# A change to a kernel

A Trainium2 kernel in raw Bass. Each change is traced through the code before it is run; then its result is given, and at the end why.

## The inputs

From the reference program:

~~~python
kernel_name = 'mk_gnn_resnorm_d4_gnn_r8_b9cd20'
~~~

The reference program's inputs, by name, type and shape:

~~~text
x: float32 [6250, 96]
src: int32 [106250]
dst: int32 [106250]
edge_attr_4: float32 [106250, 4]
edge_weight: float32 [106250]
L0_gnn_W1: float32 [96, 96]
L0_gnn_b1: float32 [96]
L0_gnn_W2: float32 [96, 96]
L0_gnn_b2: float32 [96]
L1_gnn_Wl1: float32 [96, 96]
L1_gnn_bl1: float32 [96]
L1_gnn_Wr1: float32 [96, 96]
L1_gnn_Wl2: float32 [96, 96]
L1_gnn_bl2: float32 [96]
L1_gnn_Wr2: float32 [96, 96]
L2_gnn_mlp_w: float32 [96, 192]
L2_gnn_mlp_b: float32 [96]
L3_gnn_W_node: float32 [96, 96]
L3_gnn_b_node: float32 [96]
L3_gnn_g_node: float32 [96]
L3_gnn_beta_node: float32 [96]
L3_gnn_W_edge: float32 [4, 96]
L3_gnn_b_edge: float32 [96]
L3_gnn_g_edge: float32 [96]
L3_gnn_beta_edge: float32 [96]
L3_gnn_W_msg: float32 [288, 96]
L3_gnn_b_msg: float32 [96]
L3_gnn_g_msg: float32 [96]
L3_gnn_beta_msg: float32 [96]
~~~

## The kernel

This version passes the check below. Parts that the changes do not touch are left out, as marked.

~~~python
import concourse.bass as bass
from concourse import mybir
from contextlib import ExitStack
def build(nc, x, pairs, edges, tails, mats_dram, rows_dram, bias_rows, cols, w_edge, out, N, E, F, FE):
    mats = list(mats_dram)
    fp32, bf16, fp16, i32 = mybir.dt.float32, mybir.dt.bfloat16, mybir.dt.float16, mybir.dt.int32
    ALU, ACT, AX = mybir.AluOpType, mybir.ActivationFunctionType, mybir.AxisListType
    P, U = 128, 8
    GE = P * U
    NG = -(-E // GE)
    NG += -NG % 4
    NT = NG * U
    FT, RT = E // P, E % P
    NPAD_E = NG * GE - E
    NB = -(-N // P)
    CB = 7
    assert NB % CB == 0 and F % 32 == 0 and F < P and RT
    NCH = NB // CB
    CW = CB * P
    NP = NB * P
    AW = NP + P
    MAXK = -(-N // P) + 1
# ... lines 23 to 28 stand in the diff
    KW = NB * WN
    EV = -(-VW // 4)
    assert N == NV * NVT * WN and NVT <= P and BW <= P and 2 * KW <= 512 and VW % 4 == 1 and E > P
# ... lines 32 to 38 left out
    with ctx:
        def sb(name, shape, dt=fp32):
            return ctx.enter_context(nc.sbuf_tensor(name, shape, dt))
        def pb(name, shape, dt=fp32):
            return ctx.enter_context(nc.psum_tensor(name, shape, dt))
# ... lines 44 to 50 stand in the diff
        ea6_dram = nc.dram_tensor("ea6_dram", (P, NG * 2 * KE), bf16, kind="Internal").ap()
        blocks_dram = nc.dram_tensor("blocks_dram", (NBLK, P, NB * P), bf16, kind="Internal").ap()
        parts_dram = nc.dram_tensor("parts_dram", (NP, 3 * F), bf16, kind="Internal").ap()
        idx_all = sb("idx_all", [P, NG, U], i32)
        dstrel = sb("dstrel", [P, NG, U])
        X = sb("X", [P, NB, F])
        TAB = sb("TAB", [P, NB, F])
# ... lines 58 to 69 left out
        ident = sb("ident", [P, P])
        identb = sb("identb", [P, P], bf16)
        iota0 = sb("iota0", [P, P])
        iotak = sb("iotak", [P, P])
        ones_row = sb("ones_row", [1, P])
# ... lines 75 to 77 left out
        base_row = sb("base_row", [1, NG])
        base_run = sb("base_run", [1, NG])
        basek_i = sb("basek_i", [1, NG], i32)
# ... lines 81 to 98 left out
        msq = sb("msq", [F, 1])
# ... lines 100 to 102 left out
        small = sb("small", [P, 64])
        work_all = sb("work_all", [P, 4 * CB * P])
        work = [work_all[:, i * CB * P:(i + 1) * CB * P] for i in range(4)]
        ARENA = 82272 // 4
# ... lines 107 to 140 left out
        second = Carve(0, 4 * ARENA)
        ea6 = second(NG * 2 * KE, bf16).rearrange("p (g c) -> p g c", c=2 * KE)
        w_all = second(NT).rearrange("p (g u) -> p g u", u=U)
        rows = [second(U * F).rearrange("p (u f) -> p u f", f=F) for i in range(4)]
# ... lines 145 to 151 stand in the diff
        srchot = [tail[:, t_at + i * 2 * P:t_at + (i + 1) * 2 * P].bitcast(bf16).rearrange("p (u n) -> p u n", n=P) for i in range(3)]
        t_at += 6 * P
        R = [tail[:, t_at:t_at + F], R1]
        t_at += F
        l_oh = tail[:, t_at:t_at + GE // 2].bitcast(bf16).rearrange("p (u n) -> p u n", n=P)
# ... lines 157 to 159 left out
        ps23 = pb("ps23", [P, 8, P])
        ps45 = pb("ps45", [P, 8, P])
        ps67 = pb("ps67", [P, 8, P])
# ... lines 163 to 171 left out
        def flat(ap):
            return ap.rearrange("p a b -> p (a b)")
        class Chain:
            def __init__(self, eng, semaphore, base, length):
                self.eng, self.sem, self.base, self.length, self.n = eng, semaphore, base, length, 0
            def __call__(self, ins):
                self.n += 1
                ins.then_inc(self.sem, 1)
                self.eng.wait_ge(self.sem, self.base + self.n)
            def done(self):
                assert self.n == self.length, (self.n, self.length)
# ... lines 183 to 186 left out
        tabf = TAB[:, :, :].rearrange("p b f -> p (b f)")
# ... lines 188 to 227 left out
        with nc.Block() as block:
            @block.vector
            def _(eng):
# ... lines 231 to 346 left out
            def _(eng):
# ... lines 348 to 358 left out
                eng.affine_select(out=ident[:, :], in_=ident[:, :], compare_op=ALU.not_equal, fill=1.0,
                                  base=0, pattern=[[-1, P]], channel_multiplier=1).then_inc(s_const, 1)
# ... lines 361 to 368 left out
                for sel, lo, hi in ((0, 0, 3 * CU), (1, 3 * CU, 5 * CU), (2, 5 * CU, 6 * CU)):
                    eng.affine_select(out=rowsel[:, sel:sel + 1], in_=rowsel[:, sel:sel + 1], compare_op=ALU.is_ge, fill=0.0,
                                      base=-lo, pattern=[[0, 1]], channel_multiplier=1).then_inc(s_sel, 1)
                    eng.wait_ge(s_sel, 2 * sel + 1)
                    eng.affine_select(out=rowsel[:, sel:sel + 1], in_=rowsel[:, sel:sel + 1], compare_op=ALU.is_ge, fill=0.0,
                                      base=hi - 1, pattern=[[0, 1]], channel_multiplier=-1).then_inc(s_sel, 1)
# ... lines 375 to 386 left out
            def _(eng):
# ... lines 388 to 414 left out
            def _(eng):
# ... lines 416 to 418 left out
                nc.tensor.transpose(ps01[0:NG, 4, :], gmax, ident[:, :]).then_inc(s_pe, 1)
                eng.wait_ge(s_dve, step["spread"])
                nc.tensor.matmul(ps23[:, 0, 0:NG], spread_in[0:NG, 0, :], ident[0:NG, 0:NG], start=True, stop=True)
                nc.tensor.matmul(ps23[:, 4, 0:NG], spread_in[0:NG, 1, :], ident[0:NG, 0:NG], start=True, stop=True).then_inc(s_pe, 1)
# ... lines 423 to 436 left out
                nc.tensor.matmul(ok_ps, ones_row[0:1, :], ok, start=True, stop=True).then_inc(s_pe, 1)
            @block.scalar
            def _(eng):
                eng.wait_ge(s_dve, step["first"])
                for v in range(NV):
                    if v:
                        eng.wait_ge(s_sign, v)
                    nc.scalar.activation(first_lt, first_f, ACT.Sign, bias=bound_lo[:, v:v + 1], scale=-1.0,
                                         accum_out=within[:, v:v + 1]).then_inc(s_sign, 1)
                eng.wait_ge(s_pad, 5)
                eng.wait_ge(s_ea, 32)
                for part, src4, after in ((0, ea_all, 0), (1, ea_rest, 1), (2, ea_rest, 2)):
                    if after:
                        eng.wait_ge(s_less, after)
                    for h in range(2):
                        nc.scalar.activation(ea_h[h][:, :, part, :], src4.rearrange("p g (h c) -> p g h c", h=2)[:, :, h, :],
                                             ACT.Copy).then_inc(s_act, 1)
                    eng.wait_ge(s_act, 2 * part + 2)
                for dest, part in ((3, 0), (4, 1), (5, 0)):
                    for h in range(2):
                        nc.scalar.activation(ea_h[h][:, :, dest, :], ea_h[h][:, :, part, :], ACT.Copy).then_inc(s_act, 2)
                eng.wait_ge(s_pe, 3)
                nc.scalar.activation(flat(bias_all[:, :, :]), flat(ps45[:, 0:4, :])[:, 0:5 * F], ACT.Copy).then_inc(s_bias, 1)
# ... lines 460 to 465 stand in the diff
            return nc.vector.tensor_tensor(dest, offsets[:, :].unsqueeze(1).to_broadcast([P, U, P]),
                                           dstrel[:, bass.ds(g, 1), :].rearrange("p a u -> p (a u)").unsqueeze(2).to_broadcast([P, U, P]),
                                           ALU.is_equal)
        def start_pass(link):
            link(nc.vector.tensor_scalar(basek_i[0:1, :], base_run[0:1, :], float(NP), None, ALU.min))
        def end_pass(link):
            link(nc.vector.tensor_scalar(base_run[0:1, :], base_run[0:1, :], float(P), None, ALU.add))
            link(nc.vector.tensor_scalar(iotak[:, :], iotak[:, :], float(P), None, ALU.add))
# ... lines 474 to 478 left out
        def accumulate(eng, target, g, ps):
            at = eng.value_load(basek_i[0:1, bass.ds(g, 1)], min_val=0, max_val=NP)
# ... lines 481 to 550 left out
        with nc.Block() as block:
            @block.sync
            def _(eng):
# ... lines 554 to 595 left out
            def _(eng):
# ... lines 597 to 607 left out
                def low(n):
# ... lines 609 to 657 left out
            def _(eng):
# ... lines 659 to 755 left out
            def _(eng):
# ... lines 757 to 784 left out
                def into_nodes(n):
                    is_block, i = UNITS[n % NU]
                    if is_block:
                        at, wide = i * BW, BW
                    else:
                        at, wide = eng.value_load(gather_base[0:1, i:i + 1], min_val=0, max_val=NP), P
# ... lines 791 to 794 left out
                def stray_sums(r, n_next):
# ... lines 796 to 801 left out
                    with eng.Fori(0, S) as i:
# ... lines 803 to 808 left out
                        at = eng.value_load(basek_i[0:1, bass.ds(g, 1)], min_val=0, max_val=NP)
# ... lines 810 to 846 left out
                def first(r, c):
                    k = (r - 1) * NCH + c
                    b, t = slice(c * CB, (c + 1) * CB), tt3[c % 2]
                    base = {1: 0, 2: 3, 3: 1, 4: 3}
# ... lines 851 to 945 left out
            def _(eng):
# ... lines 947 to 1103 left out
        oh_ready, k_link = sem("oh_ready"), sem("k_link")
        eaT_ps, eaT_sb, er_ps = sem("eaT_ps"), sem("eaT_sb"), sem("er_ps")
# ... lines 1106 to 1113 left out
        ea_ps2 = ps01[0:KE, 0, :].bitcast(bf16).rearrange("p (h e) -> p h e", h=2)
# ... lines 1115 to 1134 left out
        with nc.Block() as block:
            @block.gpsimd
            def _(eng):
                K = passes(eng)
                with eng.Fori(0, K) as k:
                    for g in range(NG):
                        eng.wait_ge(summed, k * NG + g + 1)
                        eng.sem_inc(loop_gate, 1)
                        for u in range(U):
                            eng.indirect_dma_start(
                                out=rows[g % NROW][:, u, :], out_offset=None, in_=table[:, :],
                                in_offset=bass.IndirectOffsetOnAxis(ap=idx_all[:, g, u:u + 1], axis=0)).then_inc(gathered[g % NROW], 16)
            @block.scalar
            def _(eng):
# ... lines 1149 to 1155 stand in the diff
                            eng.wait_ge(nd_T, k * NCH + (g // 2 + 1))
# ... lines 1157 to 1164 stand in the diff
                                             bias=cvec("b_edge"), accum_out=erst[g % 2][:, 0:1]).then_inc(er_relu, 1)
                        eng.wait_ge(er_relu, n + 1)
                        nc.scalar.activation(big2[0:F, :], big[0:F, :], ACT.Square, accum_out=erst[g % 2][:, 1:2]).then_inc(er_stat, 1)
                for c in range(NCH):
                    stddev(eng, ttr[c % 2], s1r[c % 2], v1r[c % 2], c)
            @block.vector
            def _(eng):
                K = passes(eng)
# ... lines 1173 to 1231 left out
                def second(c):
                    link = Chain(eng, nd_link, min(4 * c + 6, 4 * NCH - 1), 1)
                    ln_second(eng, link, lambda j: X[:, c * CB + j, :], ttr[c % 2], s1r[c % 2], v1r[c % 2], c).then_inc(nd_out, 1)
# ... lines 1235 to 1240 left out
            def _(eng):
                K = passes(eng)
                eng.sem_inc(summed, 4)
                eng.sem_inc(eaT_ps, 2)
                eng.sem_inc(nd_mm, 1)
                nc.tensor.matmul(ps45[:, 0, 0:F], ones_row[0:1, :], bias("L2b"), start=True, stop=True).then_inc(nd_bias, 1)
                def node_sums(k, c):
# ... lines 1248 to 1253 left out
                    for j in range(CB):
                        last = nc.tensor.matmul(ps45[:, j, 0:F], xT[0:F, j * P:(j + 1) * P], mat("L2WaT"), start=True, stop=True)
                    last.then_inc(nd_mm, 1)
                def edge_rows(k, g):
                    n = k * NG + g
# ... lines 1259 to 1264 stand in the diff
                        last = nc.tensor.matmul(ps23[0:F, u, :], w6[:, u % UH, :], eaT[g % 2][:, u // UH, :], start=True, stop=True)
                    last.then_inc(er_ps, 1)
                def sums(k, g):
                    eng.wait_ge(oh_ready, k * NG + g + 1)
                    eng.wait_ge(acc_done, k * NG + g + 1)
                    eng.wait_ge(gathered[g % NROW], k * (NG // NROW * 16 * U) + (g // NROW + 1) * (16 * U))
                    for u in range(U):
# ... lines 1272 to 1281 stand in the diff
                eng.sem_inc(loop_gate, 1)
                for c in range(NCH):
# ... lines 1284 to 1307 left out
        def batch_stddev(eng, at, n):
            eng.wait_ge(bn_var, n + 1)
            nc.scalar.activation(bcol(at + 3), bcol(at + 3), ACT.Sqrt, bias=eps_col[0:F, 0:1]).then_inc(bn_sd, 1)
        bn_var = sem("bn_var")
        def edge_constants(engine, eng):
            if engine == "scalar":
                batch_stddev(eng, 0, 0)
            if engine == "tensor":
                eng.wait_ge(bn_link, BN_LINKS + 4)
                nc.tensor.matmul(ps23[0:1, 0, 0:F], bcol(1), mat("Wfeat"), start=True, stop=True).then_inc(bn_pe, 1)
# ... lines 1318 to 1332 left out
        qst3 = [t[:, :].bitcast(bf16)[:, 0:CB * 3 * F].rearrange("p (b c) -> p b c", c=3 * F) for t in (big, big3)]
        qf = rows[0][:, :, :].rearrange("p u f -> p (u f)")[:, 0:CB * F].rearrange("p (b f) -> p b f", f=F)
        qpad = rows[1][:, :, :].rearrange("p u f -> p (u f)").bitcast(bf16)[:, 0:3 * F]
        nodes = [work[0][:, 0:CB * F].rearrange("p (b f) -> p b f", f=F), work[1][:, 0:CB * F].rearrange("p (b f) -> p b f", f=F)]
        nodesT = [work[2], work[3]]
        p_in, p_T, p_xT, p_mm, p_p, p_q = sem("p_in"), sem("p_T"), sem("p_xT"), sem("p_mm"), sem("p_p"), sem("p_q")
# ... lines 1339 to 1345 stand in the diff
                def load(c, r):
                    eng.wait_ge(p_T, c + 1)
                    eng.sem_inc(loop_gate, 1)
                    nc.scalar.activation(nodes[r], X[:, bass.ds(c * CB, CB), :], ACT.Copy).then_inc(p_in, 1)
                def copy_back(c, r):
                    eng.wait_ge(p_T, c + 3)
                    nc.scalar.activation(nodesT[r][0:F, :], ps01[0:F, 0:CB, :].rearrange("p b n -> p (b n)"), ACT.Copy).then_inc(p_xT, 1)
                def source_operands(c):
                    eng.wait_ge(p_pmm, c + 1)
                    eng.sem_inc(loop_gate, 1)
                    nc.scalar.activation(TAB[:, bass.ds(c * CB, CB), :], ps23[:, 0:CB, 0:F], ACT.Copy).then_inc(p_p, 1)
# ... lines 1357 to 1380 left out
            def _(eng):
# ... lines 1382 to 1390 left out
                def products(c, r):
                    eng.wait_ge(p_xT, c + 2)
                    eng.wait_ge(p_q, c + 1)
                    for j in range(CB):
                        last = nc.tensor.matmul(ps45[:, j, 0:F], nodesT[r][0:F, j * P:(j + 1) * P], mat("Wdst"), start=True, stop=True)
                    last.then_inc(p_qmm, 1)
                    eng.wait_ge(p_p, c + 1)
                    for j in range(CB):
# ... lines 1399 to 1404 stand in the diff
                nc.tensor.matmul(ps45[:, 0, 0:F], ones_row[0:1, :], crow[0:1, :], start=True, stop=True).then_inc(p_crow, 1)
# ... lines 1406 to 1411 stand in the diff
                        transposes(c, r)
                        products(c - 1, 1 - r)
                products(NCH - 1, 0)
            @block.vector
            def _(eng):
                edge_constants("vector", eng)
                nc.vector.memset(qpad, 0.0).then_inc(p_pad, 1)
                nc.vector.memset(spare[F:F + 2, :], 1.0).then_inc(p_pad, 1)
                eng.wait_ge(p_crow, 1)
                nc.vector.tensor_copy(bias_bc[:, :], ps45[:, 0, 0:F]).then_inc(p_q, 1)
                eng.wait_ge(p_q, 1)
                def chunk(c, r, stores):
# ... lines 1424 to 1426 left out
                    link(nc.vector.tensor_tensor(qf, ps45[:, 0:CB, 0:F], bias_bc[:, :].unsqueeze(1).to_broadcast([P, CB, F]), ALU.add))
                    eng.sem_inc(p_q, 1)
                    eng.wait_ge(m_q[r], stores * 16 + 16)
                    link(nc.vector.tensor_copy(hi, qf))
                    link(nc.vector.tensor_tensor(qf, qf, hi, ALU.subtract))
                    link(nc.vector.tensor_copy(mid, qf))
# ... lines 1433 to 1438 stand in the diff
                    chunk(i * 2 + 2, 0, i + 1)
# ... lines 1440 to 1450 stand in the diff
                store(0, 0)
                with eng.Fori(0, NCH // 2) as i:
# ... lines 1453 to 1480 stand in the diff
                        for u in range(U):
                            eng.indirect_dma_start(
                                out=rows[g % NROW][:, u, :], out_offset=None, in_=table[:, :],
# ... lines 1484 to 1509 stand in the diff
                        wait("eaT", g)
                        nc.scalar.activation(eaT[r][:, :, :], ea_ps, ACT.Copy).then_inc(q["eaTs"], 1)
                    def features(g, r):
                        wait("er", g)
                        wait("pre", g - 1)
                        nc.scalar.activation(big[0:F, :], flat(ps01[0:F, :, :]), ACT.Relu, bias=cvec("b_edge")).then_inc(q["ers"], 1)
                    def messages(g, r):
                        wait("hs", g)
                        eng.wait_ge(summed, (k + K * PH) * NG + g + 3)
# ... lines 1519 to 1545 stand in the diff
                start_phase(link, aggT)
                link(nc.vector.memset(msq[:, :], 0.0))
                link.done()
                link = Chain(eng, bn_link, EDGE_LINKS, BN_LINKS + 2)
                link(nc.vector.tensor_reduce(bcol(15), rT[:, 0:N], AX.X, ALU.add))
                eng.wait_ge(f_stat, NCH)
# ... lines 1552 to 1565 stand in the diff
                    def hots(g, s, free=False):
# ... lines 1567 to 1579 stand in the diff
                        eng.wait_ge(gathered[g % NROW], (k + K * PH) * (NG // NROW * 16 * U) + (g // NROW + 1) * (16 * U))
                        nc.vector.tensor_tensor(hsum.rearrange("p (u f) -> p u f", f=F), ps23[:, :, 0:F], rows[g % NROW][:, :, :], ALU.add).then_inc(q["hs"], 1)
                    def accumulate_sums(g, r):
                        add = accumulate(eng, aggT, g, (ps6, ps7)[r][0:F, 0:P])
                        eng.wait_ge(summed, (k + K * PH) * NG + g + 5)
                        eng.wait_ge(acc_done, (k + K * PH) * NG + g + 2)
                        add().then_inc(acc_done, 1)
                        wait("msq", g - 1)
                        nc.vector.tensor_tensor(msq[:, :], msq[:, :], (ps6, ps7)[r][0:F, P:P + 1], ALU.add).then_inc(q["msq"], 1)
# ... lines 1589 to 1601 left out
                    for g in range(NG):
                        step(g)
# ... lines 1604 to 1615 stand in the diff
                        wait("eaTs", g - 1)
                        nc.tensor.transpose(ea_ps[:, 0, :], ea6[:, g, 0:KE], identb[:, :])
                        nc.tensor.transpose(ea_ps[:, 1, :], ea6[:, g, KE:2 * KE], identb[:, :]).then_inc(q["eaT"], 1)
                    def edge_features(g):
                        wait("eaTs", g)
                        wait("ers", g - 1)
# ... lines 1622 to 1643 stand in the diff
                        wait("relu", g)
                        wait("sq", g)
                        wait("msq", g - 2)
                        eng.wait_ge(acc_done, (k + K * PH) * NG + g + 1)
# ... lines 1648 to 1654 left out
                    def step(g):
                        if g + 1 < NG:
                            preact(g + 1, (g + 1) % 2, (g + 1) // 2)
                        if g + 2 < NG:
# ... lines 1659 to 1673 stand in the diff
                        step(g)
        f_link, f_in, f_T, f_out, f_dma, f_free, f_d = sem("f_link"), sem("f_in"), sem("f_T"), sem("f_out"), sem("f_dma"), sem("f_free"), sem("f_d")
# ... lines 1676 to 1680 left out
        part = [[tabw[0:F + 2 * n, (2 * r + n) * CW:(2 * r + n + 1) * CW] for n in range(2)] for r in range(2)]
# ... lines 1682 to 1684 left out
        with nc.Block() as block:
            @block.scalar
            def _(eng):
                batch_stddev(eng, 0, 2)
                def load(c, r):
                    eng.wait_ge(f_T, c + 1)
                    eng.sem_inc(loop_gate, 1)
                    nc.scalar.activation(part[r][0], aggT[:, bass.ds(c * CW, CW)], ACT.Copy)
                    nc.scalar.activation(part[r][1], spare[0:F + 2, bass.ds(c * CW, CW)], ACT.Copy).then_inc(f_in, 1)
                load(0, 0)
                with eng.Fori(0, NCH // 2) as i:
                    for d in range(2):
                        c, r = i * 2 + (1 + d), (1 + d) % 2
                        load(c, r)
                        stddev(eng, ttf[1 - r], s1r[1 - r], v1r[1 - r], c + (root0 - 1))
                stddev(eng, ttf[0], s1r[0], v1r[0], NCH - 1 + root0)
            @block.vector
            def _(eng):
# ... lines 1703 to 1725 left out
                def second(c, r, base):
                    link = Chain(eng, f_link, base, LAST)
                    eng.wait_ge(f_free, c + 1)
                    ln_second(eng, link, lambda j: ot[r][:, j, :], ttf[r], s1r[r], v1r[r], c + root0).then_inc(f_out, 1)
                    link.done()
# ... lines 1731 to 1738 left out
            def _(eng):
                eng.sem_inc(f_T, 2)
                eng.wait_ge(f_d, 1)
                nc.tensor.transpose(ps6[0:F + 2, 0:F], scale_cols, ident[0:F, 0:F]).then_inc(f_ext, 1)
                eng.wait_ge(f_d, 2)
                def product(c, r):
                    eng.wait_ge(f_in, c + 1)
                    eng.wait_ge(f_read, c + 1)
                    for j in range(CB):
                        a, b = (x[:, j * P:(j + 1) * P] for x in part[r])
                        nc.tensor.matmul(psA[r][:, j, 0:F], a, sums_scale, start=True, stop=False)
                        last = nc.tensor.matmul(psA[r][:, j, 0:F], b, nodes_scale, start=False, stop=True)
                    last.then_inc(f_T, 1)
                product(0, 0)
                with eng.Fori(0, NCH // 2) as i:
                    for d in range(2):
                        product(i * 2 + (1 + d), (1 + d) % 2)
            @block.sync
            def _(eng):
                eng.sem_inc(f_free, 2)
                def store(c, r):
                    eng.wait_ge(f_out, c + 3)
                    eng.dma_start(out[bass.ds(c * CW, CW), :].rearrange("(b p) f -> p b f", p=P), ot[r]).then_inc(f_dma, 16)
                    eng.wait_ge(f_dma, c * 16 + 16)
                    eng.sem_inc(f_free, 1)
                with eng.Fori(0, NCH // 2) as i:
                    for r in range(2):
                        store(i * 2 + r, r)
                eng.wait_ge(f_out, NCH + 2)
                o = (NCH - 1) * CW
                eng.dma_start(out[o:(NB - 1) * P, :].rearrange("(b p) f -> p b f", p=P), ot[0][:, 0:CB - 1, :]).then_inc(f_dma, 16)
                eng.dma_start(out[(NB - 1) * P:N, :], ot[0][0:N - (NB - 1) * P, CB - 1, :]).then_inc(f_dma, 16)
                eng.wait_ge(f_dma, 16 * (NCH + 1))
# ... lines 1772 to 1774 left out
def kernel(**inputs):
# ... lines 1776 to 1779 left out
    N, F = a["x"].shape
# ... lines 1781 to 1788 left out
    for part in ("edge", "node", "msg"):
        for kind in ("b", "g", "beta"):
# ... lines 1791 to 1793 left out
    def given(name, array):
        array = np.ascontiguousarray(array)
        arrays[f"in_{name}"] = array
        return nc.dram_tensor(f"in_{name}", array.shape, mybir.dt.from_np(array.dtype), kind="ExternalInput").ap()
    x = given("x", a["x"])
    P = 128
# ... lines 1800 to 1812 left out
~~~

## The check

Each version is built for the chip and then run in the instruction-level simulator with its race detector on. The run must end, and the outputs must be finite and agree with the reference within bounds. A version can fail by a data race, a semaphore race, a deadlock, NaN or inf, wrong values, a read of memory that it has not written, or a refusal by the build. The simulator fills memory that was never written with NaN and refuses most reads of bytes that still belong to an earlier tile.

## Change 1, to the kernel above

~~~diff
--- before.py
+++ after.py
@@ -23,6 +23,11 @@
     EPS = 1e-5
     FAR = 1.0e6
     MISS = 4096.0
+    QW, QSTEP = P // 3, 5
+    QK, QLAST = 3 * QW, QSTEP * (U - 1)
+    MAXQ = -(-N // QW) + 2
+    BIG = 16384.0
+    assert QLAST < QW and QLAST + QW <= P and MAXQ <= 2 * P and NP + QLAST < BIG / 2
     WN, VW = 5, 25
     NV, NVT = 10, N // (10 * WN)
     BW = VW * WN
@@ -44,7 +49,8 @@
         def sem(name):
             return ctx.enter_context(nc.semaphore(name))
         table = nc.dram_tensor("table", (NP, F), fp32, kind="Internal").ap()
-        qtable = nc.dram_tensor("qtable", (AW, 3 * F), bf16, kind="Internal").ap()
+        qtable = nc.dram_tensor("qtable", (NP + QW + P, 3 * F), bf16, kind="Internal").ap()
+        rel_dram = nc.dram_tensor("rel_dram", (NT, P), fp32, kind="Internal").ap()
         degrow = nc.dram_tensor("degrow", (NB, P), fp32, kind="Internal").ap()
         UH, PARTS = U // 2, 6
         KE = PARTS * UH * FE
@@ -145,7 +151,12 @@
         oh = [second(U * P).rearrange("p (u n) -> p u n", n=P) for i in range(2)]
         big, big2, big3 = second(GE), second(GE), second(GE)
         eaT = [second(2 * P, bf16)[0:KE, :].rearrange("p (h e) -> p h e", h=2) for i in range(2)]
-        qwin = [second(3 * F, bf16) for i in range(2)]
+        qwin = [second(U * F, bf16).rearrange("p (u f) -> p u f", f=F) for i in range(2)]
+        iota_x = second(P + QLAST)
+        u_step, third, k_col, off_t, off_g, t_max, t_min = [small[:, at:to] for at, to in
+                                                           ((40, 40 + U), (48, 49), (49, 50), (50, 51), (51, 52), (52, 53), (53, 54))]
+        s_max, s_min, low, low_off, far_max, count_f = [small[0:1, 54 + i:55 + i] for i in range(6)]
+        qk_i, qcnt = second(NG)[0:1, :].bitcast(i32), sb("qcnt", [1, 1], i32)
         tail = spare[:, NB * F:NP]
         iota_key = tail[:, 0:P].bitcast(fp16)
         t_at = P
@@ -460,6 +471,8 @@
                 eng.wait_ge(s_bias, 16 * len(bias_rows) + 1)
         def passes(eng):
             return eng.value_load(kcnt[0:1, 0:1], min_val=1, max_val=MAXK)
+        def target_passes(eng):
+            return eng.value_load(qcnt[0:1, 0:1], min_val=1, max_val=MAXQ)
         def strays(eng):
             return eng.value_load(scnt[0:1, 0:1], min_val=1, max_val=MAXK * NG)
         def one_hot(eng, dest, g, offsets):
@@ -1149,7 +1162,11 @@
                 K = passes(eng)
                 eng.sem_inc(eaT_sb, 1)
                 eng.sem_inc(er_stat, 1)
+                def edge_rows(k, g):
+                    eng.wait_ge(eaT_ps, k * NG + (g + 3))
+                    nc.scalar.activation(eaT[g % 2][:, :, :], ea_ps2, ACT.Copy).then_inc(eaT_sb, 1)
                 with eng.Fori(0, K) as k:
+                    edge_rows(k, 0)
                     for g in range(NG):
                         n = k * NG + g
                         if g % 2 == 0 and g // 2 < NCH:
@@ -1157,8 +1174,8 @@
                             eng.wait_ge(nd_mm, k * NCH + (g // 2 + 1))
                             eng.sem_inc(loop_gate, 1)
                             nc.scalar.activation(xT[0:F, :], ps45[0:F, 0:CB, :].rearrange("p b n -> p (b n)"), ACT.Copy).then_inc(nd_xT, 1)
-                        eng.wait_ge(eaT_ps, n + 3)
-                        nc.scalar.activation(eaT[g % 2][:, :, :], ea_ps2, ACT.Copy).then_inc(eaT_sb, 1)
+                        if g + 1 < NG:
+                            edge_rows(k, g + 1)
                         eng.wait_ge(er_ps, n + 1)
                         eng.wait_ge(est_done, n + 1)
                         nc.scalar.activation(big[0:F, :], ps23[0:F, :, :].rearrange("p u e -> p (u e)"), ACT.Relu,
@@ -1259,6 +1276,8 @@
                     eng.wait_ge(eaT_sb, n + 1)
                     nc.tensor.transpose(ea_ps2[:, 0, :], ea6[:, g, 0:KE], identb[:, :])
                     nc.tensor.transpose(ea_ps2[:, 1, :], ea6[:, g, KE:2 * KE], identb[:, :]).then_inc(eaT_ps, 1)
+                def edge_features(k, g):
+                    n = k * NG + g
                     eng.wait_ge(eaT_sb, n + 2)
                     eng.wait_ge(er_stat, n + 1)
                     for u in range(U):
@@ -1272,10 +1291,16 @@
                         last = nc.tensor.matmul(sum_ps[g % 2], rows[g % NROW][:, u, :], oh[g % 2][:, u, :], start=(u == 0), stop=(u == U - 1))
                     last.then_inc(summed, 1)
                 with eng.Fori(0, K) as k:
+                    edge_rows(k, 0)
+                    edge_rows(k, 1)
+                    edge_features(k, 0)
                     for g in range(NG):
                         if g % 2 == 0 and g // 2 < NCH:
                             node_sums(k, g // 2)
-                        edge_rows(k, g)
+                        if g + 2 < NG:
+                            edge_rows(k, g + 2)
+                        if g + 1 < NG:
+                            edge_features(k, g + 1)
                         sums(k, g)
                 eng.wait_ge(acc_done, K * NG + 2)
                 eng.wait_ge(er_stat, K * NG + 1)
@@ -1339,7 +1364,17 @@
         p_r, p_tab, p_pad, p_crow, p_link = sem("p_r"), sem("p_tab"), sem("p_pad"), sem("p_crow"), sem("p_link")
         p_split, p_qmm, p_pmm = sem("p_split"), sem("p_qmm"), sem("p_pmm")
         m_q = [sem("m_q0"), sem("m_q1")]
+        t_link, t_iota, t_pe, t_rel = sem("t_link"), sem("t_iota"), sem("t_pe"), sem("t_rel")
+        rel_rows = flat(oh[0])[:, 0:CB * P]
+        rel_far = flat(oh[1])[:, 0:NT]
+        third_i, third_f = big2[:, 0:QW].bitcast(i32), big2[:, QW:2 * QW]
+        steps_f = big2[0:1, P:3 * P]
+        FULL, REST = NT // P, NT % P
+        assert FULL + 1 == CB and REST % U == 0 and P % U == 0
         with nc.Block() as block:
+            @block.gpsimd
+            def _(eng):
+                eng.iota(third_i, pattern=[[3, QW]], base=3, channel_multiplier=-1).then_inc(t_iota, 1)
             @block.scalar
             def _(eng):
                 edge_constants("scalar", eng)
@@ -1399,6 +1434,7 @@
                         last = nc.tensor.matmul(ps23[:, j, 0:F], nodesT[r][0:F, j * P:(j + 1) * P], mat("Wsrc"), start=True, stop=True)
                     last.then_inc(p_pmm, 1)
                     eng.wait_ge(p_r, c + 1)
+                    eng.wait_ge(t_link, 22)
                     nc.tensor.matmul(ps6[0:F, :], mat("Wnode"), nodesT[r][0:F, 0:4 * P], start=True, stop=True)
                     nc.tensor.matmul(ps7[0:F, 0:CW - 4 * P], mat("Wnode"), nodesT[r][0:F, 4 * P:CW], start=True, stop=True).then_inc(p_mm, 1)
                 eng.wait_ge(bn_link, EDGE_LINKS)
@@ -1406,6 +1442,16 @@
                 eng.sem_inc(p_xT, 1)
                 eng.sem_inc(p_r, 1)
                 transposes(0, 0)
+                eng.wait_ge(t_link, 2)
+                for c in range(FULL + 1):
+                    wide = P if c < FULL else REST
+                    last = nc.tensor.transpose(ps67[0:wide, c, :], flat(dstrel[:, :, :])[:, c * P:c * P + wide], ident[:, :])
+                last.then_inc(t_pe, 1)
+                eng.wait_ge(t_link, 5)
+                nc.tensor.transpose(ps45[0:1, CB, :], t_max, ident[:, :])
+                nc.tensor.transpose(ps23[0:1, CB, :], t_min, ident[:, :]).then_inc(t_pe, 1)
+                eng.wait_ge(t_link, 16)
+                nc.tensor.matmul(ps67[:, CB, 0:1], ones_row[0:1, :], low_off, start=True, stop=True).then_inc(t_pe, 1)
                 with eng.Fori(0, NCH // 2) as i:
                     for d in range(2):
                         c, r = i * 2 + (1 + d), (1 + d) % 2
@@ -1433,6 +1479,34 @@
                     link.done()
                     nc.vector.tensor_tensor(lo, qf, mid, ALU.subtract).then_inc(p_split, 1)
                     eng.wait_ge(p_split, c + 1)
+                tlink = Chain(eng, t_link, 0, 22)
+                tlink(nc.vector.tensor_scalar(u_step, iota0[:, 0:U], float(QSTEP), None, ALU.mult))
+                tlink(nc.vector.tensor_tensor(dstrel[:, :, :], dstrel[:, :, :], u_step.unsqueeze(1).to_broadcast([P, NG, U]), ALU.subtract))
+                tlink(nc.vector.scalar_tensor_tensor(out=rel_far, in0=flat(dstrel[:, :, :]), scalar=FAR / 2.0, in1=flat(dstrel[:, :, :]), op0=ALU.is_lt, op1=ALU.mult))
+                tlink(nc.vector.tensor_reduce(t_max, rel_far, AX.X, ALU.max))
+                tlink(nc.vector.tensor_reduce(t_min, flat(dstrel[:, :, :]), AX.X, ALU.min))
+                eng.wait_ge(t_pe, 1)
+                tlink(nc.vector.tensor_copy(rel_rows[:, 0:FULL * P], flat(ps67[:, 0:FULL, :])))
+                tlink(nc.vector.tensor_copy(rel_rows[0:REST, FULL * P:CB * P], ps67[0:REST, FULL, :]))
+                eng.wait_ge(t_pe, 2)
+                tlink(nc.vector.tensor_reduce(s_max, ps45[0:1, CB, :], AX.X, ALU.max))
+                tlink(nc.vector.tensor_reduce(s_min, ps23[0:1, CB, :], AX.X, ALU.min))
+                tlink(nc.vector.tensor_scalar(low, s_min, 0.0, None, ALU.is_lt))
+                tlink(nc.vector.tensor_scalar(far_max, s_max, float(P * QW), None, ALU.subtract))
+                tlink(nc.vector.tensor_scalar(steps_f[:, 0:P], iota0[0:1, :], float(QW), s_max, ALU.mult, ALU.is_le))
+                tlink(nc.vector.tensor_scalar(steps_f[:, P:2 * P], iota0[0:1, :], float(QW), far_max, ALU.mult, ALU.is_le))
+                tlink(nc.vector.tensor_reduce(count_f, steps_f, AX.X, ALU.add))
+                tlink(nc.vector.tensor_tensor(count_f, count_f, low, ALU.add))
+                tlink(nc.vector.tensor_scalar(low_off, low, -float(QW), None, ALU.mult))
+                tlink(nc.vector.tensor_scalar(count_f, count_f, 1.0, None, ALU.max))
+                tlink(nc.vector.tensor_copy(qcnt[0:1, :], count_f))
+                eng.wait_ge(t_iota, 1)
+                tlink(nc.vector.tensor_copy(third_f, third_i))
+                tlink(nc.vector.tensor_scalar(third_f, third_f, 0.0, None, ALU.is_le))
+                tlink(nc.vector.tensor_reduce(third, third_f, AX.X, ALU.add))
+                eng.wait_ge(t_pe, 3)
+                tlink(nc.vector.tensor_copy(off_t, ps67[:, CB, 0:1]))
+                tlink.done()
                 chunk(0, 0, 0)
                 with eng.Fori(0, NCH // 2) as i:
                     chunk(i * 2 + 1, 1, i)
@@ -1440,11 +1514,15 @@
             @block.sync
             def _(eng):
                 eng.wait_ge(p_pad, 2)
-                for r in range(2):
-                    eng.dma_start(qtable[NP + r * (P // 2):NP + (r + 1) * (P // 2), :], qpad[r * (P // 2):(r + 1) * (P // 2), :]).then_inc(m_q[r], 16)
+                eng.dma_start(qtable[0:QW, :], qpad[0:QW, :]).then_inc(m_q[0], 16)
+                eng.dma_start(qtable[NP + QW:NP + QW + P, :], qpad[:, :]).then_inc(m_q[1], 16)
+                eng.wait_ge(t_link, 7)
+                eng.dma_start(rel_dram[0:FULL * P, :].rearrange("(c p) e -> p c e", p=P),
+                              rel_rows[:, 0:FULL * P].rearrange("p (c e) -> p c e", e=P)).then_inc(t_rel, 16)
+                eng.dma_start(rel_dram[FULL * P:NT, :], rel_rows[0:REST, FULL * P:CB * P]).then_inc(t_rel, 16)
                 def store(c, r):
                     eng.wait_ge(p_split, c + 1)
-                    eng.dma_start(qtable[bass.ds(c * CW, CW), :].rearrange("(b p) f -> p b f", p=P), qst3[r]).then_inc(m_q[r], 16)
+                    eng.dma_start(qtable[bass.ds(c * CW + QW, CW), :].rearrange("(b p) f -> p b f", p=P), qst3[r]).then_inc(m_q[r], 16)
                     eng.wait_ge(p_p, c + 2)
                     eng.dma_start(table[bass.ds(c * CW, CW), :].rearrange("(b p) f -> p b f", p=P),
                                   TAB[:, bass.ds(c * CB, CB), :]).then_inc(p_tab, 16)
@@ -1453,28 +1531,30 @@
                     store(i * 2 + 1, 1)
                     store(i * 2 + 2, 0)
                 eng.wait_ge(p_tab, 16 * NCH)
+                eng.wait_ge(t_rel, 32)
                 eng.wait_ge(m_q[0], 16 * (NCH // 2 + 1) + 16)
                 eng.wait_ge(m_q[1], 16 * (NCH // 2) + 16)
         PH = 1
-        v_link = sem("v_link")
-        names = "oh ohb eaT eaTs ohT ohTs er ers pre hs relu sq msq".split()
+        q_link, q_step = sem("q_link"), sem("q_step")
+        names = "oh eaT eaTs ohTs er ers pre hs relu sq msq".split()
         q = {name: sem(f"q_{name}") for name in names}
         q_win = [sem("q_win0"), sem("q_win1")]
+        q_rel = sem("q_rel")
         q_pass, f_stat, f_deg = sem("q_pass"), sem("f_stat"), sem("f_deg")
         tabf = TAB[:, :, :].rearrange("p b f -> p (b f)")
         UF = U * F
         h32, hsum = [tabf[:, r * UF:(r + 1) * UF] for r in range(2)], big3[:, 0:UF]
         sqbuf = [work[1 + r][:, 0:UF].rearrange("p (u f) -> p u f", f=F) for r in range(2)]
         oh32 = [oh[0], oh[1], *(tabf[:, 2 * UF + i * GE:2 * UF + (i + 1) * GE].rearrange("p (u n) -> p u n", n=P) for i in range(2))]
-        ohb = [tabf[:, 2 * UF + 2 * GE:2 * UF + 3 * GE].bitcast(bf16)[:, r * GE:(r + 1) * GE].rearrange("p (u n) -> p u n", n=P) for r in range(2)]
-        ohT_sb = big2[:, :].bitcast(bf16)[:, 0:GE].rearrange("p (u e) -> p u e", e=P)
-        ohT_ps = ps45[:, 0:4, :].rearrange("p b n -> p (b n)").bitcast(bf16).rearrange("p (u e) -> p u e", e=P)
+        rel_row = tabf[0:QK, 2 * UF + 2 * GE:2 * UF + 3 * GE]
+        rel_own = work[0][:, 0:NT]
+        ohT = [big2[:, :].bitcast(bf16)[0:QK, r * GE:(r + 1) * GE].rearrange("p (u e) -> p u e", e=P) for r in range(2)]
         ea_ps = ps45[0:KE, 4, :].bitcast(bf16).rearrange("p (h e) -> p h e", h=2)
         with nc.Block() as block:
             @block.gpsimd
             def _(eng):
-                K = passes(eng)
-                with eng.Fori(0, K) as k:
+                K, KQ = passes(eng), target_passes(eng)
+                with eng.Fori(0, KQ) as k:
                     for g in range(NG):
                         eng.wait_ge(q["hs"], k * NG + max(g - 1, 2))
                         eng.sem_inc(loop_gate, 1)
@@ -1484,26 +1564,29 @@
                                 in_offset=bass.IndirectOffsetOnAxis(ap=idx_all[:, g, u:u + 1], axis=0)).then_inc(gathered[g % NROW], 16)
             @block.sync
             def _(eng):
-                K = passes(eng)
+                K, KQ = passes(eng), target_passes(eng)
                 eng.dma_start(spare[F:F + 1, 0:NP], degrow.rearrange("(a b) p -> a (b p)", a=1)).then_inc(f_deg, 16)
                 eng.wait_ge(f_deg, 16)
-                with eng.Fori(0, K) as k:
+                with eng.Fori(0, KQ) as k:
                     eng.wait_ge(q_pass, k + 1)
                     eng.sem_inc(loop_gate, 1)
                     for g in range(NG):
-                        at = eng.value_load(basek_i[0:1, g:g + 1], min_val=0, max_val=NP)
+                        eng.wait_ge(q["ohTs"], k * NG + g + 2)
+                        eng.dma_start(rel_row, rel_dram[g * U:(g + 1) * U, :].rearrange("(a u) e -> a (u e)", a=1).to_broadcast([QK, GE])).then_inc(q_rel, 16)
+                        at = eng.value_load(qk_i[0:1, g:g + 1], min_val=0, max_val=NP + QW)
                         eng.wait_ge(q["pre"], k * NG + g + 1)
-                        eng.dma_start(qwin[g % 2][:, :], qtable[bass.ds(at, P), :]).then_inc(q_win[g % 2], 16)
+                        for u in range(U):
+                            eng.dma_start(qwin[g % 2][0:QK, u, :], qtable[bass.ds(at + QSTEP * u, QW), :].rearrange("n (t f) -> (n t) f", f=F)).then_inc(q_win[g % 2], 16)
             @block.scalar
             def _(eng):
-                K = passes(eng)
+                K, KQ = passes(eng), target_passes(eng)
                 for c in range(NCH):
                     w = min(CW, N - c * CW)
                     nc.scalar.activation(work[1][0:F, 0:w], rT[:, c * CW:c * CW + w], ACT.Square, accum_out=bn[:, 16 + c:17 + c]).then_inc(f_stat, 1)
                     eng.wait_ge(f_stat, c + 1)
                 batch_stddev(eng, 8, 1)
                 eng.sem_inc(loop_gate, 1)
-                with eng.Fori(0, K) as k:
+                with eng.Fori(0, KQ) as k:
                     def wait(name, g):
                         eng.wait_ge(q[name], k * NG + g + 3)
                     def operands(g, r):
@@ -1519,27 +1602,20 @@
                         nc.scalar.activation(h32[r], hsum, ACT.Relu).then_inc(q["relu"], 1)
                         wait("relu", g)
                         nc.scalar.activation(flat(sqbuf[r]), h32[r], ACT.Square).then_inc(q["sq"], 1)
-                    def narrow_hots(g, s):
-                        wait("oh", g)
-                        wait("ohT", g - 2)
-                        nc.scalar.activation(flat(ohb[s % 2]), flat(oh32[s]), ACT.Copy).then_inc(q["ohb"], 1)
-                    narrow_hots(0, 0)
                     operands(0, 0)
                     operands(1, 1)
-                    narrow_hots(1, 1)
                     features(0, 0)
                     features(1, 1)
                     operands(2, 0)
                     for g in range(NG):
                         messages(g, g % 2)
                         if g + 2 < NG:
-                            narrow_hots(g + 2, (g + 2) % 4)
                             features(g + 2, g % 2)
                         if g + 3 < NG:
                             operands(g + 3, (g + 3) % 2)
             @block.vector
             def _(eng):
-                K = passes(eng)
+                K, KQ = passes(eng), target_passes(eng)
                 for name in names:
                     eng.sem_inc(q[name], 2)
                 link = Chain(eng, k_link, K * (PH * 4) + PH * 4, 4)
@@ -1552,14 +1628,22 @@
                 link(nc.vector.tensor_reduce(bcol(23), bn[:, 16:16 + NCH], AX.X, ALU.add))
                 batchnorm(eng, link, bcol(15), bcol(23), N, "g_node", "beta_node", 8, 1)
                 link.done()
-                with eng.Fori(0, K) as k:
-                    link = Chain(eng, k_link, k * 3 + (K * (PH * 4) + (PH * 4 + 4)), 3)
-                    start_pass(link)
-                    vlink = Chain(eng, v_link, k * 3, 3)
-                    vlink(nc.vector.tensor_scalar(flat(w_all[:, :, :]), flat(dstrel[:, :, :]), iotak[:, 0:1], 0.0, ALU.subtract, ALU.is_ge))
-                    vlink(nc.vector.tensor_scalar(work[0][:, 0:NG * U], flat(dstrel[:, :, :]), iotak[:, 0:1], float(P), ALU.subtract, ALU.is_lt))
-                    vlink(nc.vector.tensor_tensor(flat(w_all[:, :, :]), flat(w_all[:, :, :]), work[0][:, 0:NG * U], ALU.mult))
-                    vlink.done()
+                with eng.Fori(0, KQ) as k:
+                    link = Chain(eng, q_link, k * 12, 12)
+                    link(nc.vector.tensor_scalar(off_g, off_t, 0.0, None, ALU.max))
+                    link(nc.vector.tensor_scalar(iota_x[:, 0:P], iota0[:, :], off_g, -QLAST - BIG, ALU.add, ALU.add))
+                    link(nc.vector.tensor_scalar(iota_x[:, P:P + QLAST], iota0[:, 0:QLAST], off_g, P - QLAST - BIG, ALU.add, ALU.add))
+                    link(nc.vector.tensor_tensor(k_col, third, off_t, ALU.add))
+                    link(nc.vector.tensor_scalar(base_run[0:1, :], base_row[0:1, :], off_g[0:1, :], float(NP), ALU.add, ALU.min))
+                    link(nc.vector.tensor_copy(basek_i[0:1, :], base_run[0:1, :]))
+                    link(nc.vector.tensor_scalar(base_run[0:1, :], base_row[0:1, :], off_t[0:1, :], float(NP), ALU.add, ALU.min))
+                    link(nc.vector.tensor_scalar(qk_i[0:1, :], base_run[0:1, :], float(QW), None, ALU.add))
+                    edges_t, flags = flat(dstrel[:, :, :]), flat(w_all[:, :, :])
+                    link(nc.vector.tensor_scalar(flags, edges_t, off_t, 0.0, ALU.subtract, ALU.is_ge))
+                    link(nc.vector.tensor_scalar(rel_own, edges_t, off_t, float(QW), ALU.subtract, ALU.is_lt))
+                    link(nc.vector.tensor_tensor(flags, flags, rel_own, ALU.mult))
+                    link(nc.vector.scalar_tensor_tensor(out=rel_own, in0=flags, scalar=-BIG, in1=edges_t, op0=ALU.mult, op1=ALU.add))
+                    link.done()
                     eng.sem_inc(q_pass, 1)
                     def wait(name, g):
                         eng.wait_ge(q[name], k * NG + g + 3)
@@ -1567,13 +1651,13 @@
                         if not free:
                             eng.wait_ge(summed, (k + K * PH) * NG + (g + 1))
                         for u in range(U):
-                            last = nc.vector.tensor_scalar(oh32[s][:, u, :], iotak[:, :], dstrel[:, g, u:u + 1],
-                                                           None, ALU.is_equal)
+                            last = nc.vector.tensor_scalar(oh32[s][:, u, :], iota_x[:, QLAST - QSTEP * u:QLAST - QSTEP * u + P],
+                                                           rel_own[:, g * U + u:g * U + u + 1], None, ALU.is_equal)
                         last.then_inc(q["oh"], 1)
                     def transposed(g, r):
-                        wait("ohT", g)
-                        wait("pre", g - 1)
-                        nc.vector.tensor_copy(flat(ohT_sb), flat(ohT_ps)).then_inc(q["ohTs"], 1)
+                        eng.wait_ge(q_rel, k * (NG * 16) + 16 * (g + 1))
+                        wait("pre", g - 2)
+                        nc.vector.tensor_scalar(flat(ohT[r]), rel_row, k_col[0:QK, :], None, ALU.is_equal).then_inc(q["ohTs"], 1)
                     def add_rows(g):
                         wait("pre", g)
                         wait("relu", g - 1)
@@ -1604,12 +1688,12 @@
                     accumulate_sums(NG - 1, 1)
                     eng.wait_ge(acc_done, (k + K * PH) * NG + (NG + 2))
                     wait("msq", NG - 1)
-                    end_pass(link)
-                    link.done()
+                    nc.vector.tensor_scalar(off_t, off_t, float(QW), None, ALU.add).then_inc(q_step, 1)
+                    eng.wait_ge(q_step, k + 1)
             @block.tensor
             def _(eng):
-                K = passes(eng)
-                with eng.Fori(0, K) as k:
+                K, KQ = passes(eng), target_passes(eng)
+                with eng.Fori(0, KQ) as k:
                     def wait(name, g):
                         eng.wait_ge(q[name], k * NG + g + 3)
                     def edge_rows(g):
@@ -1622,22 +1706,14 @@
                         for u in range(U):
                             last = nc.tensor.matmul(ps01[0:F, u, :], w6[:, u % UH, :], eaT[g % 2][:, u // UH, :], start=True, stop=True)
                         last.then_inc(q["er"], 1)
-                    def turned_hots(g):
-                        wait("ohb", g)
-                        wait("ohTs", g - 1)
-                        for u in range(U):
-                            last = nc.tensor.transpose(ohT_ps[:, u, :], ohb[g % 2][:, u, :], identb[:, :])
-                        last.then_inc(q["ohT"], 1)
                     def preact(g, r, half):
                         wait("ers", g)
                         wait("ohTs", g)
                         wait("hs", g - 1)
-                        eng.wait_ge(q_win[r], (k * (NG // 2) + half) * 16 + 16)
+                        eng.wait_ge(q_win[r], (k * (NG // 2) + half) * (16 * U) + 16 * U)
                         for u in range(U):
                             nc.tensor.matmul(ps23[:, u, 0:F], big[0:F, u * P:(u + 1) * P], mat("Wfeat"), start=True, stop=False)
-                            for part in range(3):
-                                last = nc.tensor.matmul(ps23[:, u, 0:F], ohT_sb[:, u, :], qwin[r][:, part * F:(part + 1) * F],
-                                                        start=False, stop=part == 2)
+                            last = nc.tensor.matmul(ps23[:, u, 0:F], ohT[r][:, u, :], qwin[r][0:QK, u, :], start=False, stop=True)
                         last.then_inc(q["pre"], 1)
                     def sums(g, s):
                         r = s % 2
@@ -1659,15 +1735,11 @@
                             edge_features(g + 2)
                         if g + 3 < NG:
                             edge_rows(g + 3)
-                        if g + 2 < NG:
-                            turned_hots(g + 2)
                         sums(g, g % 4)
                     edge_rows(0)
-                    turned_hots(0)
                     edge_rows(1)
                     edge_features(0)
                     preact(0, 0, 0)
-                    turned_hots(1)
                     edge_features(1)
                     edge_rows(2)
                     for g in range(NG):
~~~

### Trace

1. Diff in order.
- Constants: QW=42, QSTEP=5, QK=126, QLAST=35, BIG=16384, plus an assert.
- `qtable` becomes NP+170 rows; new `rel_dram` (NT,P).
- `qwin` is [P,8,F]; new `iota_x`, `qk_i`, `qcnt`, and columns 40..59 of `small`.
- `target_passes` reads `qcnt`.
- Edge block: scalar and PE run `edge_rows` ahead; `edge_features` is split off (ps01, ps23, `eaT`, `eaT_ps`, `eaT_sb`, `er_ps`, `er_stat`).
- Projection block: an iota, a 22-link vector chain, PE transposes into ps67, ps45, ps23, rel stores, shifted qtable stores.
- Message block: KQ passes, 12-link chain, broadcast DMA of `rel_row`, eight window DMAs per group, double-buffered `ohT`; `narrow_hots` and `turned_hots` are removed.

2. Sizes. `assert FULL + 1 == CB` gives 769 to 895 for NT, and NG is a multiple of 4, so NG is 100 (800), 104 or 108. The old TAB carving needs 16F+3072 ≤ NB·F. N = 50·NVT ≤ 6400 and NB%7==0 make NB at most 49, so F=96, NP=6272 and UF=768. `rel_row` ends at 1536+3072=4608 of 4704. MAXQ ≤ 152 and 6307 < 8192: the asserts hold.

3. Does `second` still fit in 82272 bytes? Growth is `qwin` 2·5·96·2=1920, `iota_x` 672 and `qk_i` 416, each rounded up to 32 bytes, altogether 3008. With FE=4 and NG=104 the sum is ea6 39936, w_all 3328, rows 12288, oh 8192, big 12288, eaT 1024, qwin 3072, plus 1088: 81216. That leaves 1056. FE=5 would already have exceeded the arena before. Printed lines fit.

4. Edge block, PE order: rows(0), rows(1), feat(0), then per g node_sums, rows(g+2), feat(g+1), sums(g). Initial values are `eaT_ps`=2, `eaT_sb`=1, `er_stat`=1.
rows(1) waits `eaT_sb` 2, met by scalar `edge_rows(k, 0)`, which waits `eaT_ps` 3. At g=0 node_sums needs scalar's xT copy, which comes before `edge_rows(k, 1)`. rows(2) waits `eaT_sb` 3, and feat(1) waits `er_stat` 2, the square of group 0, after `er_ps` 1. At g=50 feat(51) needs square 50; scalar reaches it through feat(50), issued at trip 49. At g=NG-1 neither extra call runs. No cycle appears in the printed waits; the vector's `est_done` lines are left out, though sums(g-1) already precedes feat(g+1).

5. Is `eaT[(g+1)%2]` overwritten early? Its last reader is feat(g-1). Scalar waited `er_ps` for g-1 in its preceding trip, so the reader is complete. `ea_ps2` is rewritten only after `eaT_sb` shows the previous copy. ps23 waits `er_stat` n+1. At pass change, scalar has waited `er_ps` of NG-1. All ordered.

6. Projection chain count: u_step 1, dstrel 2, rel_far 3, t_max 4, t_min 5, copies 6 and 7, s_max 8, s_min 9, low 10, far_max 11, steps 12 and 13, count 14 and 15, low_off 16, max 17, qcnt 18, third 19 to 21, off_t 22. The waits on 2, 5, 7, 16 and 22 name the right producers. `t_pe` reaches 1, 2, 3 in PE order, and no wait points backwards.

7. PSUM use there. The transposes fill ps67 rows 0..6; link 7 has read them before the matmul into row CB=7, behind `t_link` 16. ps45 row 7 and ps23 row 7 follow `t_link` 5, which the vector passes only after copying ps45 row 0 into `bias_bc`. The later `Wnode` matmuls wait 22, after off_t's read. The Trainium skill's PSUM page makes two engines on one bank and quadrant an error; these waits separate them. Operands are fp32 transposes with fp32 outputs, and iota writes SBUF only.

8. Aliases: `third_i` takes big2 0:84, `steps_f` 128:384; `qst3` uses big and big3. `rel_rows` (896) and `rel_far` (832) lie in oh[0] and oh[1], unused by other printed lines of this block. Other users of `small` 40..59 are left out.

9. Index algebra. dstrel becomes dst-base-5u. `third` counts j with 3(j+1) ≤ p, so it is floor(p/3). Window row p holds node floor(p/3), part p%3, as `"n (t f) -> (n t) f"` lays out. Start is base+off_t+QW+5u; node n sits at row QW+n. Equality with `k_col` gives dst = base+off_t+5u+n. Correct, hi, mid and lo summing in one matmul. The last window ends before row NP+42+35+42 = NP+119, within the NP+170 rows; pads at both ends are zeroed, and the smallest start is 0 at off_t=-42.

10. One-hot. Column j for u holds j-5u+off_g-BIG; `rel_own` is rel-BIG inside the window and rel outside. A match gives j = dst-base-off_g, in 0..76 normally. In the low pass off_g=0 and j=rel+5u lies in 0..34. Outside edges are at least -35 while iota stays below about 127+6300-16384: no match. Every real edge falls in one window, since the count is floor(s_max/42)+1 plus the low pass.

11. Message semaphores. Chain: off_g, two iota, k_col, base_run, basek, base_run, qk_i, two flags, product, rel_own: 12, as `k * 12` states. Each name starts at 2. rel DMA g waits `ohTs` k·NG+g+2, so group g-1 is read; vector waits 16(g+1), with one rel DMA in flight. Windows for g wait `pre` k·NG+g+1, so group g-2 is done; preact waits 128 per half. For g=0: 128; g=2: 256; g=103: 52·128, and the next pass starts from 6656. The skill's DMA page warns of two DMAs sharing a semaphore; here the wait is for the whole total of all eight, and the next batch starts only afterwards.

12. Does the removal lose an order? `turned_hots` was the printed route from `oh` to PE; printed `sums` waits relu, sq, msq and acc_done, not `oh`; its remaining lines are left out. The old chain oh, ohb, ohT, ohTs, pre, hs forced `hots(g)` before `add_rows(g)` in vector order. The skill calls VectorE's queue strict FIFO, and `hs` leads to `relu`, for which sums waits. The order survives through that chain.

13. `ohT[r]` waits `pre` g-2, matching two buffers, if the left-out caller passes the parity. New cycles? transposed(g) needs rel(g), which needs pre(g-3) and ohTs(g-1): weaker than the old pre(g-1). `rel_own` in work[0] stays clear of `sqbuf` in work[1] and work[2]. `off_t` steps only after acc_done and msq of the pass, and `q_step` closes it.

14. Forecast: no printed line yields a fault. The riskiest access is the `oh32` read in `sums` without a direct wait, closed by `wait("relu", g)` behind `hs`; next is `qwin`, closed by the 16·U total. Hidden `small` columns and the caller of `transposed` remain open. A pass is expected.

Verdict before the run: it passes the check (chance of passing: 77 in 100).

### Result

The version passed the check. It also gave the right result on a Trainium2 chip.

## Why change 1 passed

A near version failed with a data race:

~~~text
PsumBankConflict: PSUM bank conflict (core 0): DVE READ(ps45) and the earlier PE WRITE(ps45) both use PSUM bank 5, partitions 0-31, and nothing orders them: the earlier instruction is PE instruction #12175 and engine DVE is only synchronized with PE instructions through #12161.
Prior Instruction I-34455 :  PE Matmult out=[dt.float32@ps45_set+768:[[1024, 128], [1, 96]]] in=[dt.float32@M_set+960:[[1152, 96], [1, 96]], dt.float32@work_all_set+2560:[[3584, 96], [1, 128]]] start_tensor_calc=True stop_tensor_calc=True tile_size=(128, 128) tile_position=(0, 0)  update:S[p_qmm]++1
[cut]
~~~

From that version to this one:

~~~diff
--- before.py
+++ after.py
@@ -1435,4 +1435,5 @@
                     last.then_inc(p_pmm, 1)
                     eng.wait_ge(p_r, c + 1)
+                    eng.wait_ge(t_link, 22)
                     nc.tensor.matmul(ps6[0:F, :], mat("Wnode"), nodesT[r][0:F, 0:4 * P], start=True, stop=True)
                     nc.tensor.matmul(ps7[0:F, 0:CW - 4 * P], mat("Wnode"), nodesT[r][0:F, 4 * P:CW], start=True, stop=True).then_inc(p_mm, 1)
@@ -1451,5 +1452,5 @@
                 nc.tensor.transpose(ps23[0:1, CB, :], t_min, ident[:, :]).then_inc(t_pe, 1)
                 eng.wait_ge(t_link, 16)
-                nc.tensor.matmul(ps45[:, CB, 0:1], ones_row[0:1, :], low_off, start=True, stop=True).then_inc(t_pe, 1)
+                nc.tensor.matmul(ps67[:, CB, 0:1], ones_row[0:1, :], low_off, start=True, stop=True).then_inc(t_pe, 1)
                 with eng.Fori(0, NCH // 2) as i:
                     for d in range(2):
@@ -1505,5 +1506,5 @@
                 tlink(nc.vector.tensor_reduce(third, third_f, AX.X, ALU.add))
                 eng.wait_ge(t_pe, 3)
-                tlink(nc.vector.tensor_copy(off_t, ps45[:, CB, 0:1]))
+                tlink(nc.vector.tensor_copy(off_t, ps67[:, CB, 0:1]))
                 tlink.done()
                 chunk(0, 0, 0)
~~~

The easiest place to break was the broadcast that carries `low_off` to `off_t`. Vector reads it as link 22, but before its loop PE waits only for `t_link` 16.

In the near version the value sat in `ps45[:, CB, 0:1]`, row 7, which shares a bank with rows 4 to 6. `products(0, 0)` writes those rows after waits on `p_xT` and `p_q` only. `p_q` 1 is already met by the `bias_bc` copy, before any `tlink`. The message names PE's write at `ps45_set+768`, which is row 6 and carries `p_qmm`, and a DVE read of ps45 in bank 5. The read is link 22's copy, the only read of `ps45` that the repair moves.

Now the value lies in row 7 of ps67. `eng.wait_ge(t_link, 22)` stands before the `Wnode` matmuls into `ps6` and `ps7`; their aliasing with ps67 is not printed. The earlier reads of ps45 and ps23 row 7 are links 8 and 9, so the wait on 16 covers them.

The rule is in the message and in the Trainium skill's PSUM page: two engines on one bank and quadrant need an order, whatever the addresses. By that page, accesses that do meet raise `PSUM_COLLISION` and can return wrong data; no chip run of the near version is shown.

The trace in hindsight. Step 7 decided it: it put the later matmuls behind `t_link` 22, after `off_t`'s read, and separated the engines by bank and quadrant. Step 14 instead ranked the `oh32` read as riskiest.

Step 2 is false in "gives 769 to 895": `FULL + 1 == CB` with CB=7 allows 768 to 895, so that assert alone does not exclude NG=96. Step 8 is false in "`third_i` takes big2 0:84": `third_i` takes 0:42 and `third_f` takes 42:84, which leaves the alias finding unchanged.

Steps 8, 12 and 13 rest partly on left-out users of `small`, the vector step order and the caller of `transposed`. The passing check settles these doubts for the tested inputs; the chip's right result was reported separately.

To carry over. When a small PSUM value is parked in a spare row, list the later matmuls into the other rows of that bank, and check that each waits for the link that reads the value, not only for an earlier link of the same chain.
